# A change to a kernel

A Trainium2 kernel in raw Bass. Each change is traced through the code before it is run; then its result is given, and at the end why.

## The inputs

From the reference program:

~~~python
kernel_name = 'mk_cond_resid_d1_seqx_r4_3d6235'
_drawn_inputs = setup_inputs
def setup_inputs(seed: int=0):
    np.random.seed(seed)
    _w = jnp.asarray
    def _rec_inputs():
        import jax
        import jax.numpy as jnp
        _rk = jax.random.key(seed)
        x = -0.000125 + 0.9999 * jax.random.normal(jax.random.fold_in(_rk, 1), (64, 64, 1024), jnp.float32)
        _lenS = 64 - jax.random.randint(jax.random.fold_in(_rk, 7), (64,), 0, max(1, 64 // 4) + 1, jnp.int32)
        _lenS2 = 64 - jax.random.randint(jax.random.fold_in(_rk, 8), (64,), 0, max(1, 64 // 4) + 1, jnp.int32)
        itok_B_3_7 = jax.random.randint(jax.random.fold_in(_rk, 11), (64,), 3, 8, jnp.int32)
        return (x, itok_B_3_7)
    x, itok_B_3_7 = _rec_inputs()
    def _L0_cond_setup():
        import jax, jax.numpy as jnp
        import numpy as np
        RANK = 16
        ALPHA = 16.0
        SCALING = ALPHA / RANK
        N_ADAPTERS = 8
        IN_F = 1024
        OUT_F = 1024
        BATCH = 4
        SEQ = 512
        key = jax.random.key(seed)
        kx, ka, kb, ki = jax.random.split(key, 4)
        x = jax.random.normal(kx, (BATCH, SEQ, IN_F), dtype=jnp.float32)
        A = jax.random.normal(ka, (N_ADAPTERS, OUT_F, RANK), dtype=jnp.float32) * 0.02
        B = jax.random.normal(kb, (N_ADAPTERS, RANK, IN_F), dtype=jnp.float32) * 0.02
        adapter_ids = jax.random.randint(ki, (BATCH,), 0, N_ADAPTERS, dtype=jnp.int32)
        return {'x': x, 'A': A, 'B': B, 'adapter_ids': adapter_ids}
    _L0_cond_all = _L0_cond_setup()
    _L0_cond_in = {k: v for k, v in _L0_cond_all.items() if k in ('A', 'B')}
    del _L0_cond_all
    return {'x': x, 'itok_B_3_7': itok_B_3_7, 'L0_cond_A': _L0_cond_in['A'], 'L0_cond_B': _L0_cond_in['B']}
def setup_inputs(seed=0):
    import zlib
    import numpy as np
    out = dict(_drawn_inputs(seed))
    spreads = {}
    factors = {}
    for name, (base, spread) in spreads.items():
        noise = np.random.default_rng([zlib.crc32(name.encode()), seed]).standard_normal(out[name].shape)
        drawn = base * np.exp(spread * noise) if base else spread * noise
        out[name] = jnp.asarray(drawn.astype(out[name].dtype))
    for name, factor in factors.items():
        out[name] = (out[name] * factor).astype(out[name].dtype)
    return out
~~~

## The kernel

This version passes the check below.

~~~python
from contextlib import ExitStack
import numpy as np
import concourse.bass as bass
from concourse import mybir
def lora_kernel(nc: bass.Bass, x: bass.AP, ids: bass.AP, a_in: bass.AP, b_in: bass.AP, out: bass.AP):
    F32, F32R, I32 = mybir.dt.float32, mybir.dt.float32r, mybir.dt.int32
    ALU = mybir.AluOpType
    SEQS, SEQ, D = x.shape
    ADAPTERS, RANK, _ = b_in.shape
    P = 128
    CHUNKS = D // P
    PER_TILE = P // SEQ
    DUO_SEQS = 2 * PER_TILE
    DUOS = SEQS // DUO_SEQS
    TILES = 2 * DUOS
    BANK = 512
    HALF = CHUNKS // 2
    HALVES = D // BANK
    J = BANK // P
    QUAD = 2 * RANK
    K_UP = 4 * RANK
    UNITS = 4
    B_UNITS = 2
    A_BANKS = 4
    A_BY_ACT = (1, 3, 5, 7)
    A_BY_DVE = (0, 2, 4, 6)
    B_HOME, A_HOME, PARTS_HOME = TILES - 1, TILES - 2, TILES - 6
    B_OWN = CHUNKS * RANK
    rows = x.rearrange("s t d -> (s t) d").rearrange("(n p) d -> p n d", p=P)
    out_rows = out.rearrange("s t d -> (s t) d").rearrange("(n p) d -> p n d", p=P)
    LOADS = [(0, 1), (1, 2)] + [(t, t + 2) for t in range(2, TILES, 2)]
    LOAD_OF = {tile: n for n, (first, end) in enumerate(LOADS) for tile in range(first, end)}
    ctx = ExitStack()
    with ctx:
        def sb(name, shape, dt=F32):
            return ctx.enter_context(nc.sbuf_tensor(name, shape, dt))
        def pb(name, shape):
            return ctx.enter_context(nc.psum_tensor(name, shape, F32))
        def sem(name):
            return ctx.enter_context(nc.semaphore(name))
        x_all = sb("x_all", [P, TILES, D])
        id_row = sb("id_row", [1, SEQS], I32)
        b_table = sb("b_table", [P, ADAPTERS * B_OWN])
        a_table = sb("a_table", [P, ADAPTERS * BANK], F32R)
        ident = sb("ident", [P, P])
        x_t = [sb(f"x_t{i}", [P, CHUNKS, 2, P]) for i in range(2)]
        b_duo = [sb(f"b_duo{i}", [P, DUO_SEQS, CHUNKS, QUAD]) for i in range(2)]
        bx_parts = [sb(f"bx_parts{i}", [P, DUO_SEQS, P], F32R) for i in range(2)]
        a_duo = [sb(f"a_duo{i}", [P, DUO_SEQS, BANK], F32R) for i in range(2)]
        b_nat = x_all[:, B_HOME, :]
        a_nat = x_all[:, A_HOME, :].rearrange("p (a h j r) -> p a h j r", a=ADAPTERS, h=HALVES, j=J)
        a_parts = (x_all[:, PARTS_HOME:A_HOME, :].rearrange("p n d -> p (n d)")
                   .rearrange("p (a j h e t r) -> p a j h e t r", a=ADAPTERS, j=J, h=HALVES, e=2, t=2))
        t_bank = [pb(f"t_bank{i}", [P, BANK]) for i in range(2)]
        bx_bank = [pb(f"bx_bank{i}", [P, BANK]) for i in range(2)]
        y_banks = [pb(f"y_banks{i}", [P, D]) for i in range(2)]
        ids_loaded = sem("ids_loaded")
        a_loaded = sem("a_loaded")
        b_loaded = sem("b_loaded")
        x_loaded = [sem(f"x_loaded{n}") for n in range(len(LOADS))]
        stored = sem("stored")
        ident_steps = sem("ident_steps")
        parts_zeroed = sem("parts_zeroed")
        a_high_act = sem("a_high_act")
        a_high_dve = sem("a_high_dve")
        a_rest_dve = sem("a_rest_dve")
        a_rest_act = sem("a_rest_act")
        t_filled = sem("t_filled")
        t_copied = sem("t_copied")
        a_filled = sem("a_filled")
        a_copied_act = sem("a_copied_act")
        a_copied_dve = sem("a_copied_dve")
        a_gathered = sem("a_gathered")
        b_gathered = sem("b_gathered")
        bx_done = sem("bx_done")
        high_done = sem("high_done")
        rest_done = sem("rest_done")
        parts_done = sem("parts_done")
        y_filled = sem("y_filled")
        y_drained = sem("y_drained")
        block = ctx.enter_context(nc.Block())
        def a_bank(a):
            half = a % A_BANKS // 2
            return y_banks[a % 2][:, half * BANK:(half + 1) * BANK]
        def a_part(h, copy, part):
            return a_parts[:, :, :, h, copy, part, :]
        def a_rounded(h, copy, part):
            return a_part(h, copy, part).bitcast(F32R)
        def a_row(a):
            return a_table[:, a * BANK:(a + 1) * BANK]
        def own_tokens(duo, first_row, end_row):
            blocks = (bx_parts[duo % 2][first_row:end_row, :, :]
                      .rearrange("k (t s) (b n) -> k t (s b) n", t=2, b=PER_TILE))
            return blocks[:, :, 0::PER_TILE + 1, :]
        @block.sync
        def _(sp):
            sp.dma_start(a_nat.rearrange("p a h j r -> p a (h j r)"),
                         a_in.rearrange("a (p h j) r -> p a (h j r)", h=HALVES, j=J)).then_inc(a_loaded, 16)
            for n, (first, end) in enumerate(LOADS):
                if end > PARTS_HOME:
                    sp.wait_ge(a_filled, ADAPTERS)
                sp.dma_start(x_all[:, first:end, :], rows[:, first:end, :]).then_inc(x_loaded[n], 16)
            for tile in range(TILES):
                sp.wait_ge(y_drained, tile + 1)
                sp.dma_start(out_rows[:, tile, :], x_all[:, tile, :]).then_inc(stored, 16)
            sp.wait_ge(stored, 16 * TILES)
        @block.gpsimd
        def _(pool):
            nc.gpsimd.memset(ident[:, :], 0.0).then_inc(ident_steps, 1)
            pool.wait_ge(ident_steps, 1)
            nc.gpsimd.affine_select(out=ident[:, :], in_=ident[:, :], compare_op=ALU.not_equal, fill=1.0,
                                    base=0, pattern=[[-1, P]], channel_multiplier=1).then_inc(ident_steps, 1)
            for i in range(2):
                nc.gpsimd.memset(bx_parts[i][:, :, :].bitcast(F32), 0.0).then_inc(parts_zeroed, 1)
            pool.wait_ge(ids_loaded, 16)
            def adapters_of(duo):
                return nc.values_load_multi_w_load_instructions(
                    id_row[0:1, duo * DUO_SEQS:(duo + 1) * DUO_SEQS], engines=[pool.engine],
                    min_val=0, max_val=ADAPTERS - 1,
                    skip_runtime_bounds_check_because="the ids are indices of the adapters")[1]
            def gather_b(duo, adapters):
                if duo >= 2:
                    pool.wait_ge(bx_done, duo - 1)
                    pool.wait_ge(parts_done, duo - 1)
                for k in range(DUO_SEQS):
                    last = nc.gpsimd.tensor_copy(b_duo[duo % 2][:, k, :, :].rearrange("p c (e r) -> p c e r", e=2),
                                                 b_table[:, bass.ds(adapters[k] * B_OWN, B_OWN)]
                                                 .rearrange("p (c r) -> p c r", c=CHUNKS).unsqueeze(2)
                                                 .to_broadcast([P, CHUNKS, 2, RANK]))
                last.then_inc(b_gathered, 1)
            def gather_a(duo, adapters):
                if duo >= 2:
                    pool.wait_ge(y_filled, 2 * (duo - 1))
                    pool.wait_ge(parts_done, duo)
                for k in range(DUO_SEQS):
                    last = nc.gpsimd.tensor_copy(a_duo[duo % 2][:, k, :],
                                                 a_table[:, bass.ds(adapters[k] * BANK, BANK)])
                last.then_inc(a_gathered, 1)
            def double_parts(duo):
                pool.wait_ge(rest_done, duo + 1)
                pool.wait_ge(a_gathered, duo + 1)
                nc.gpsimd.tensor_copy(own_tokens(duo, K_UP, 2 * K_UP),
                                      own_tokens(duo, 0, K_UP)).then_inc(parts_done, 1)
            pool.wait_ge(t_copied, B_UNITS)
            here = adapters_of(0)
            gather_b(0, here)
            for duo in range(DUOS):
                if duo + 1 < DUOS:
                    after = adapters_of(duo + 1)
                    gather_b(duo + 1, after)
                if duo == 0:
                    pool.wait_ge(a_copied_act, len(A_BY_ACT))
                    pool.wait_ge(a_copied_dve, len(A_BY_DVE))
                gather_a(duo, here)
                double_parts(duo)
                here = after
        @block.tensor
        def _(pe):
            pe.wait_ge(ident_steps, 2)
            pe.wait_ge(b_loaded, 16)
            for unit in range(B_UNITS):
                for c in range(HALF):
                    last = nc.tensor.transpose(t_bank[unit][:, c * P:(c + 1) * P],
                                               b_nat[:, (unit * HALF + c) * P:(unit * HALF + c + 1) * P], ident[:, :])
                last.then_inc(t_filled, 1)
            def a_unit(a):
                if a == 0:
                    pe.wait_ge(a_high_act, HALVES)
                    pe.wait_ge(a_rest_act, 1)
                    pe.wait_ge(a_rest_dve, HALVES + 1)
                before = a - A_BANKS
                if before in A_BY_ACT:
                    pe.wait_ge(a_copied_act, A_BY_ACT.index(before) + 1)
                if before in A_BY_DVE:
                    pe.wait_ge(a_copied_dve, A_BY_DVE.index(before) + 1)
                filled = a_bank(a).rearrange("k (p j) -> k p j", j=J)
                for j in range(J):
                    part_rows = a_parts[:, a, j, :, :, :, :].rearrange("p h e t r -> p (h e t r)")
                    last = nc.tensor.transpose(filled[:, :, j], part_rows, ident[:, :])
                last.then_inc(a_filled, 1)
            def transpose_unit(duo, unit):
                tile, half = unit // 2, unit % 2
                pe.wait_ge(x_loaded[LOAD_OF[2 * duo + tile]], 16)
                pe.wait_ge(t_copied, B_UNITS + UNITS * duo + unit - 1)
                for c in range(HALF):
                    at = (half * HALF + c) * P
                    last = nc.tensor.transpose(t_bank[unit % 2][:, c * P:(c + 1) * P],
                                               x_all[:, 2 * duo + tile, at:at + P], ident[:, :])
                last.then_inc(t_filled, 1)
            def down(duo, first, end):
                if first == 0:
                    pe.wait_ge(b_gathered, duo + 1)
                    if duo >= 2:
                        pe.wait_ge(rest_done, duo - 1)
                pe.wait_ge(t_copied, B_UNITS + UNITS * duo + (3 if end <= HALF else 4))
                for c in range(first, end):
                    for k in range(DUO_SEQS):
                        tile, s = k // PER_TILE, k % PER_TILE
                        last = nc.tensor.matmul(bx_bank[duo % 2][k * QUAD:(k + 1) * QUAD, 0:SEQ],
                                                b_duo[duo % 2][:, k, c, :],
                                                x_t[duo % 2][:, c, tile, s * SEQ:(s + 1) * SEQ],
                                                start=(c == 0), stop=(c == CHUNKS - 1))
                if end == CHUNKS:
                    last.then_inc(bx_done, 1)
            def up(duo):
                pe.wait_ge(a_gathered, duo + 1)
                pe.wait_ge(parts_done, duo + 1)
                for tile in range(2):
                    if duo == 0:
                        pe.wait_ge(a_copied_act, len(A_BY_ACT))
                        pe.wait_ge(a_copied_dve, len(A_BY_DVE))
                    else:
                        pe.wait_ge(y_drained, 2 * (duo - 1) + tile + 1)
                    for s in range(PER_TILE):
                        for h in range(HALVES):
                            ranks = slice(h * K_UP, (h + 1) * K_UP)
                            k = tile * PER_TILE + s
                            last = nc.tensor.matmul(y_banks[tile][:, h * BANK:(h + 1) * BANK],
                                                    bx_parts[duo % 2][ranks, k, :], a_duo[duo % 2][ranks, k, :],
                                                    start=(s == 0), stop=(s == PER_TILE - 1))
                    last.then_inc(y_filled, 1)
            transpose_unit(0, 0)
            transpose_unit(0, 1)
            for a in range(A_BANKS):
                a_unit(a)
            transpose_unit(0, 2)
            transpose_unit(0, 3)
            for a in range(A_BANKS, ADAPTERS):
                a_unit(a)
            for duo in range(DUOS):
                if duo + 1 < DUOS:
                    transpose_unit(duo + 1, 0)
                    transpose_unit(duo + 1, 1)
                down(duo, 0, HALF)
                if duo + 1 < DUOS:
                    transpose_unit(duo + 1, 2)
                    transpose_unit(duo + 1, 3)
                down(duo, HALF, CHUNKS)
                if duo:
                    up(duo - 1)
            up(DUOS - 1)
        @block.scalar
        def _(act):
            act.dma_start(b_nat, b_in.rearrange("a r i -> (a r) i")).then_inc(b_loaded, 16)
            act.dma_start(id_row[:, :], ids.rearrange("(o s) -> o s", o=1)).then_inc(ids_loaded, 16)
            act.wait_ge(a_loaded, 16)
            for h in range(HALVES):
                nc.scalar.copy(a_rounded(h, 1, 0), a_nat[:, :, h, :, :]).then_inc(a_high_act, 1)
            act.wait_ge(a_rest_dve, 1)
            nc.scalar.copy(a_rounded(0, 1, 1), a_part(0, 0, 1)).then_inc(a_rest_act, 1)
            for unit in range(B_UNITS):
                act.wait_ge(t_filled, unit + 1)
                nc.scalar.copy(
                    b_table[:, :].rearrange("p (a c r) -> p c a r", a=ADAPTERS, c=CHUNKS)
                    [:, unit * HALF:(unit + 1) * HALF],
                    t_bank[unit][:, :].rearrange("p (c a r) -> p c a r", c=HALF, a=ADAPTERS)).then_inc(t_copied, 1)
            def copy_x(duo, unit):
                tile, half = unit // 2, unit % 2
                act.wait_ge(t_filled, B_UNITS + UNITS * duo + unit + 1)
                nc.scalar.copy(x_t[duo % 2][:, half * HALF:(half + 1) * HALF, tile, :],
                               t_bank[unit % 2][:, :].rearrange("p (c n) -> p c n", c=HALF)).then_inc(t_copied, 1)
            def copy_a(a):
                act.wait_ge(a_filled, a + 1)
                nc.scalar.copy(a_row(a), a_bank(a)).then_inc(a_copied_act, 1)
            def split_high(duo):
                act.wait_ge(bx_done, duo + 1)
                if duo < 2:
                    act.wait_ge(parts_zeroed, duo + 1)
                else:
                    act.wait_ge(y_filled, 2 * (duo - 1))
                for k in range(DUO_SEQS):
                    s = k % PER_TILE
                    last = nc.scalar.copy(bx_parts[duo % 2][0:QUAD, k, s * SEQ:(s + 1) * SEQ],
                                          bx_bank[duo % 2][k * QUAD:(k + 1) * QUAD, 0:SEQ])
                last.then_inc(high_done, 1)
            copy_x(0, 0)
            copy_x(0, 1)
            copy_a(A_BY_ACT[0])
            copy_a(A_BY_ACT[1])
            copy_x(0, 2)
            copy_x(0, 3)
            copy_a(A_BY_ACT[2])
            copy_a(A_BY_ACT[3])
            for duo in range(DUOS):
                if duo + 1 < DUOS:
                    for unit in range(UNITS):
                        copy_x(duo + 1, unit)
                split_high(duo)
        @block.vector
        def _(dve):
            dve.wait_ge(a_loaded, 16)
            for h in range(HALVES):
                nc.vector.tensor_copy(a_rounded(h, 0, 0), a_nat[:, :, h, :, :]).then_inc(a_high_dve, 1)
            for h in range(HALVES):
                dve.wait_ge(a_high_dve, h + 1)
                nc.vector.tensor_tensor(a_rounded(h, 0, 1), a_nat[:, :, h, :, :], a_part(h, 0, 0),
                                        ALU.subtract).then_inc(a_rest_dve, 1)
            dve.wait_ge(a_rest_dve, HALVES)
            nc.vector.tensor_copy(a_rounded(1, 1, 1), a_part(1, 0, 1)).then_inc(a_rest_dve, 1)
            for a in A_BY_DVE:
                dve.wait_ge(a_filled, a + 1)
                nc.vector.tensor_copy(a_row(a), a_bank(a)).then_inc(a_copied_dve, 1)
            def split_rest(duo):
                dve.wait_ge(high_done, duo + 1)
                for k in range(DUO_SEQS):
                    s = k % PER_TILE
                    cols = slice(s * SEQ, (s + 1) * SEQ)
                    last = nc.vector.tensor_tensor(bx_parts[duo % 2][QUAD:K_UP, k, cols],
                                                   bx_bank[duo % 2][k * QUAD:(k + 1) * QUAD, 0:SEQ],
                                                   bx_parts[duo % 2][0:QUAD, k, cols], ALU.subtract)
                last.then_inc(rest_done, 1)
            def add_x(duo, tile):
                dve.wait_ge(y_filled, 2 * duo + tile + 1)
                here = x_all[:, 2 * duo + tile, :].rearrange("n (p h j) -> n p h j", h=HALVES, j=J)
                product = y_banks[tile][:, :].rearrange("n (h p j) -> n p h j", h=HALVES, j=J)
                nc.vector.tensor_tensor(here, product, here, ALU.add).then_inc(y_drained, 1)
            split_rest(0)
            for duo in range(1, DUOS):
                add_x(duo - 1, 0)
                split_rest(duo)
                add_x(duo - 1, 1)
            add_x(DUOS - 1, 0)
            add_x(DUOS - 1, 1)
def kernel(x, itok_B_3_7, L0_cond_A, L0_cond_B):
    import concourse.bacc as bacc
    from concourse.bass_utils import run_bass_kernel_spmd
    nc = bacc.Bacc("TRN2", target_bir_lowering=False, num_devices=1)
    arrays, args = {}, []
    for name, a in (("x", x), ("ids", itok_B_3_7), ("A", L0_cond_A), ("B", L0_cond_B)):
        a = np.ascontiguousarray(a)
        arrays[f"in_{name}"] = a
        args.append(nc.dram_tensor(f"in_{name}", a.shape, mybir.dt.from_np(a.dtype), kind="ExternalInput").ap())
    out = nc.dram_tensor("out_y", x.shape, mybir.dt.float32, kind="ExternalOutput").ap()
    lora_kernel(nc, *args, out)
    return run_bass_kernel_spmd(nc, [arrays], core_ids=[0]).results[0]["out_y"]
~~~

## The check

Each version is built for the chip and then run in the instruction-level simulator with its race detector on. The run must end, and the outputs must be finite and agree with the reference within bounds. A version can fail by a data race, a semaphore race, a deadlock, NaN or inf, wrong values, a read of memory that it has not written, or a refusal by the build. The simulator fills memory that was never written with NaN and refuses most reads of bytes that still belong to an earlier tile.

## Change 1, to the kernel above

~~~diff
--- before.py
+++ after.py
@@ -24,8 +24,11 @@
     A_BANKS = 4
     A_BY_ACT = (1, 3, 5, 7)
     A_BY_DVE = (0, 2, 4, 6)
+    OWN_BY_POOL, OWN_BY_DVE = (0, 1, 2), 3
     B_HOME, A_HOME, PARTS_HOME = TILES - 1, TILES - 2, TILES - 6
     B_OWN = CHUNKS * RANK
+    WARM_UPS = 24
+    T_BANKS = 3
     rows = x.rearrange("s t d -> (s t) d").rearrange("(n p) d -> p n d", p=P)
     out_rows = out.rearrange("s t d -> (s t) d").rearrange("(n p) d -> p n d", p=P)
     LOADS = [(0, 1), (1, 2)] + [(t, t + 2) for t in range(2, TILES, 2)]
@@ -51,8 +54,8 @@
         a_nat = x_all[:, A_HOME, :].rearrange("p (a h j r) -> p a h j r", a=ADAPTERS, h=HALVES, j=J)
         a_parts = (x_all[:, PARTS_HOME:A_HOME, :].rearrange("p n d -> p (n d)")
                    .rearrange("p (a j h e t r) -> p a j h e t r", a=ADAPTERS, j=J, h=HALVES, e=2, t=2))
-        t_bank = [pb(f"t_bank{i}", [P, BANK]) for i in range(2)]
-        bx_bank = [pb(f"bx_bank{i}", [P, BANK]) for i in range(2)]
+        t_bank = [pb(f"t_bank{i}", [P, BANK]) for i in range(T_BANKS)]
+        bx_bank = pb("bx_bank", [P, BANK])
         y_banks = [pb(f"y_banks{i}", [P, D]) for i in range(2)]
         ids_loaded = sem("ids_loaded")
         a_loaded = sem("a_loaded")
@@ -70,7 +73,8 @@
         a_filled = sem("a_filled")
         a_copied_act = sem("a_copied_act")
         a_copied_dve = sem("a_copied_dve")
-        a_gathered = sem("a_gathered")
+        a_gathered_pool = sem("a_gathered_pool")
+        a_gathered_dve = sem("a_gathered_dve")
         b_gathered = sem("b_gathered")
         bx_done = sem("bx_done")
         high_done = sem("high_done")
@@ -88,6 +92,13 @@
             return a_part(h, copy, part).bitcast(F32R)
         def a_row(a):
             return a_table[:, a * BANK:(a + 1) * BANK]
+        def own_bx(duo, k):
+            bank = t_bank[(B_UNITS + UNITS * duo + 1) % T_BANKS] if duo == DUOS - 1 else bx_bank
+            return bank[k * QUAD:(k + 1) * QUAD, 0:SEQ]
+        def adapters_of(engine, first, end):
+            return nc.values_load_multi_w_load_instructions(
+                id_row[0:1, first:end], engines=[engine.engine], min_val=0, max_val=ADAPTERS - 1,
+                skip_runtime_bounds_check_because="the ids are indices of the adapters")[1]
         def own_tokens(duo, first_row, end_row):
             blocks = (bx_parts[duo % 2][first_row:end_row, :, :]
                       .rearrange("k (t s) (b n) -> k t (s b) n", t=2, b=PER_TILE))
@@ -113,50 +124,50 @@
             for i in range(2):
                 nc.gpsimd.memset(bx_parts[i][:, :, :].bitcast(F32), 0.0).then_inc(parts_zeroed, 1)
             pool.wait_ge(ids_loaded, 16)
-            def adapters_of(duo):
-                return nc.values_load_multi_w_load_instructions(
-                    id_row[0:1, duo * DUO_SEQS:(duo + 1) * DUO_SEQS], engines=[pool.engine],
-                    min_val=0, max_val=ADAPTERS - 1,
-                    skip_runtime_bounds_check_because="the ids are indices of the adapters")[1]
-            def gather_b(duo, adapters):
+            def gather_b(duo):
+                adapters = adapters_of(pool, duo * DUO_SEQS, (duo + 1) * DUO_SEQS)
                 if duo >= 2:
                     pool.wait_ge(bx_done, duo - 1)
-                    pool.wait_ge(parts_done, duo - 1)
                 for k in range(DUO_SEQS):
                     last = nc.gpsimd.tensor_copy(b_duo[duo % 2][:, k, :, :].rearrange("p c (e r) -> p c e r", e=2),
                                                  b_table[:, bass.ds(adapters[k] * B_OWN, B_OWN)]
                                                  .rearrange("p (c r) -> p c r", c=CHUNKS).unsqueeze(2)
                                                  .to_broadcast([P, CHUNKS, 2, RANK]))
                 last.then_inc(b_gathered, 1)
+                return adapters
             def gather_a(duo, adapters):
+                if duo >= 1:
+                    pool.wait_ge(parts_done, duo)
                 if duo >= 2:
                     pool.wait_ge(y_filled, 2 * (duo - 1))
-                    pool.wait_ge(parts_done, duo)
-                for k in range(DUO_SEQS):
+                for k in OWN_BY_POOL:
                     last = nc.gpsimd.tensor_copy(a_duo[duo % 2][:, k, :],
                                                  a_table[:, bass.ds(adapters[k] * BANK, BANK)])
-                last.then_inc(a_gathered, 1)
+                last.then_inc(a_gathered_pool, 1)
             def double_parts(duo):
+                pool.wait_ge(a_gathered_pool, duo + 1)
+                pool.wait_ge(b_gathered, min(duo + 3, DUOS))
                 pool.wait_ge(rest_done, duo + 1)
-                pool.wait_ge(a_gathered, duo + 1)
                 nc.gpsimd.tensor_copy(own_tokens(duo, K_UP, 2 * K_UP),
                                       own_tokens(duo, 0, K_UP)).then_inc(parts_done, 1)
             pool.wait_ge(t_copied, B_UNITS)
-            here = adapters_of(0)
-            gather_b(0, here)
+            here = gather_b(0)
+            after = gather_b(1)
+            pool.wait_ge(a_copied_act, len(A_BY_ACT))
+            pool.wait_ge(a_copied_dve, len(A_BY_DVE))
+            gather_a(0, here)
             for duo in range(DUOS):
+                here = after
+                if duo + 2 < DUOS:
+                    after = gather_b(duo + 2)
+                double_parts(duo)
                 if duo + 1 < DUOS:
-                    after = adapters_of(duo + 1)
-                    gather_b(duo + 1, after)
-                if duo == 0:
-                    pool.wait_ge(a_copied_act, len(A_BY_ACT))
-                    pool.wait_ge(a_copied_dve, len(A_BY_DVE))
-                gather_a(duo, here)
-                double_parts(duo)
-                here = after
+                    gather_a(duo + 1, here)
         @block.tensor
         def _(pe):
             pe.wait_ge(ident_steps, 2)
+            for _ in range(WARM_UPS):
+                nc.tensor.transpose(t_bank[0][:, 0:P], ident[:, :], ident[:, :])
             pe.wait_ge(b_loaded, 16)
             for unit in range(B_UNITS):
                 for c in range(HALF):
@@ -180,30 +191,30 @@
                 last.then_inc(a_filled, 1)
             def transpose_unit(duo, unit):
                 tile, half = unit // 2, unit % 2
+                filled = B_UNITS + UNITS * duo + unit
                 pe.wait_ge(x_loaded[LOAD_OF[2 * duo + tile]], 16)
-                pe.wait_ge(t_copied, B_UNITS + UNITS * duo + unit - 1)
+                if filled >= T_BANKS:
+                    pe.wait_ge(t_copied, filled - T_BANKS + 1)
                 for c in range(HALF):
                     at = (half * HALF + c) * P
-                    last = nc.tensor.transpose(t_bank[unit % 2][:, c * P:(c + 1) * P],
+                    last = nc.tensor.transpose(t_bank[filled % T_BANKS][:, c * P:(c + 1) * P],
                                                x_all[:, 2 * duo + tile, at:at + P], ident[:, :])
                 last.then_inc(t_filled, 1)
-            def down(duo, first, end):
-                if first == 0:
-                    pe.wait_ge(b_gathered, duo + 1)
-                    if duo >= 2:
-                        pe.wait_ge(rest_done, duo - 1)
-                pe.wait_ge(t_copied, B_UNITS + UNITS * duo + (3 if end <= HALF else 4))
-                for c in range(first, end):
+            def down(duo):
+                pe.wait_ge(b_gathered, duo + 1)
+                if 1 <= duo < DUOS - 1:
+                    pe.wait_ge(rest_done, duo)
+                pe.wait_ge(t_copied, B_UNITS + UNITS * (duo + 1))
+                for c in range(CHUNKS):
                     for k in range(DUO_SEQS):
                         tile, s = k // PER_TILE, k % PER_TILE
-                        last = nc.tensor.matmul(bx_bank[duo % 2][k * QUAD:(k + 1) * QUAD, 0:SEQ],
-                                                b_duo[duo % 2][:, k, c, :],
+                        last = nc.tensor.matmul(own_bx(duo, k), b_duo[duo % 2][:, k, c, :],
                                                 x_t[duo % 2][:, c, tile, s * SEQ:(s + 1) * SEQ],
                                                 start=(c == 0), stop=(c == CHUNKS - 1))
-                if end == CHUNKS:
-                    last.then_inc(bx_done, 1)
+                last.then_inc(bx_done, 1)
             def up(duo):
-                pe.wait_ge(a_gathered, duo + 1)
+                pe.wait_ge(a_gathered_pool, duo + 1)
+                pe.wait_ge(a_gathered_dve, duo + 1)
                 pe.wait_ge(parts_done, duo + 1)
                 for tile in range(2):
                     if duo == 0:
@@ -229,13 +240,9 @@
                 a_unit(a)
             for duo in range(DUOS):
                 if duo + 1 < DUOS:
-                    transpose_unit(duo + 1, 0)
-                    transpose_unit(duo + 1, 1)
-                down(duo, 0, HALF)
-                if duo + 1 < DUOS:
-                    transpose_unit(duo + 1, 2)
-                    transpose_unit(duo + 1, 3)
-                down(duo, HALF, CHUNKS)
+                    for unit in range(UNITS):
+                        transpose_unit(duo + 1, unit)
+                down(duo)
                 if duo:
                     up(duo - 1)
             up(DUOS - 1)
@@ -243,22 +250,23 @@
         def _(act):
             act.dma_start(b_nat, b_in.rearrange("a r i -> (a r) i")).then_inc(b_loaded, 16)
             act.dma_start(id_row[:, :], ids.rearrange("(o s) -> o s", o=1)).then_inc(ids_loaded, 16)
-            act.wait_ge(a_loaded, 16)
-            for h in range(HALVES):
-                nc.scalar.copy(a_rounded(h, 1, 0), a_nat[:, :, h, :, :]).then_inc(a_high_act, 1)
-            act.wait_ge(a_rest_dve, 1)
-            nc.scalar.copy(a_rounded(0, 1, 1), a_part(0, 0, 1)).then_inc(a_rest_act, 1)
             for unit in range(B_UNITS):
                 act.wait_ge(t_filled, unit + 1)
                 nc.scalar.copy(
                     b_table[:, :].rearrange("p (a c r) -> p c a r", a=ADAPTERS, c=CHUNKS)
                     [:, unit * HALF:(unit + 1) * HALF],
                     t_bank[unit][:, :].rearrange("p (c a r) -> p c a r", c=HALF, a=ADAPTERS)).then_inc(t_copied, 1)
+            act.wait_ge(a_loaded, 16)
+            for h in range(HALVES):
+                nc.scalar.copy(a_rounded(h, 1, 0), a_nat[:, :, h, :, :]).then_inc(a_high_act, 1)
+            act.wait_ge(a_rest_dve, 1)
+            nc.scalar.copy(a_rounded(0, 1, 1), a_part(0, 0, 1)).then_inc(a_rest_act, 1)
             def copy_x(duo, unit):
                 tile, half = unit // 2, unit % 2
                 act.wait_ge(t_filled, B_UNITS + UNITS * duo + unit + 1)
                 nc.scalar.copy(x_t[duo % 2][:, half * HALF:(half + 1) * HALF, tile, :],
-                               t_bank[unit % 2][:, :].rearrange("p (c n) -> p c n", c=HALF)).then_inc(t_copied, 1)
+                               t_bank[(B_UNITS + UNITS * duo + unit) % T_BANKS][:, :]
+                               .rearrange("p (c n) -> p c n", c=HALF)).then_inc(t_copied, 1)
             def copy_a(a):
                 act.wait_ge(a_filled, a + 1)
                 nc.scalar.copy(a_row(a), a_bank(a)).then_inc(a_copied_act, 1)
@@ -271,7 +279,7 @@
                 for k in range(DUO_SEQS):
                     s = k % PER_TILE
                     last = nc.scalar.copy(bx_parts[duo % 2][0:QUAD, k, s * SEQ:(s + 1) * SEQ],
-                                          bx_bank[duo % 2][k * QUAD:(k + 1) * QUAD, 0:SEQ])
+                                          own_bx(duo, k))
                 last.then_inc(high_done, 1)
             copy_x(0, 0)
             copy_x(0, 1)
@@ -306,7 +314,7 @@
                     s = k % PER_TILE
                     cols = slice(s * SEQ, (s + 1) * SEQ)
                     last = nc.vector.tensor_tensor(bx_parts[duo % 2][QUAD:K_UP, k, cols],
-                                                   bx_bank[duo % 2][k * QUAD:(k + 1) * QUAD, 0:SEQ],
+                                                   own_bx(duo, k),
                                                    bx_parts[duo % 2][0:QUAD, k, cols], ALU.subtract)
                 last.then_inc(rest_done, 1)
             def add_x(duo, tile):
@@ -314,11 +322,24 @@
                 here = x_all[:, 2 * duo + tile, :].rearrange("n (p h j) -> n p h j", h=HALVES, j=J)
                 product = y_banks[tile][:, :].rearrange("n (h p j) -> n p h j", h=HALVES, j=J)
                 nc.vector.tensor_tensor(here, product, here, ALU.add).then_inc(y_drained, 1)
-            split_rest(0)
-            for duo in range(1, DUOS):
-                add_x(duo - 1, 0)
+            def gather_a(duo):
+                k = duo * DUO_SEQS + OWN_BY_DVE
+                adapter = adapters_of(dve, k, k + 1)[0]
+                if duo >= 2:
+                    dve.wait_ge(y_filled, 2 * (duo - 1))
+                nc.vector.tensor_copy(a_duo[duo % 2][:, OWN_BY_DVE, :],
+                                      a_table[:, bass.ds(adapter * BANK, BANK)]).then_inc(a_gathered_dve, 1)
+            dve.wait_ge(ids_loaded, 16)
+            dve.wait_ge(a_copied_act, len(A_BY_ACT))
+            dve.wait_ge(a_copied_dve, len(A_BY_DVE))
+            gather_a(0)
+            for duo in range(DUOS):
                 split_rest(duo)
-                add_x(duo - 1, 1)
+                for tile in range(2):
+                    if duo:
+                        add_x(duo - 1, tile)
+                if duo + 1 < DUOS:
+                    gather_a(duo + 1)
             add_x(DUOS - 1, 0)
             add_x(DUOS - 1, 1)
 def kernel(x, itok_B_3_7, L0_cond_A, L0_cond_B):
~~~

### Trace

**1. The hunks.** P=128, DUO_SEQS=4, DUOS=16, TILES=32, QUAD=32, K_UP=64, PARTS_HOME=26.
- Constants: `OWN_BY_POOL`, `OWN_BY_DVE`, `WARM_UPS`, `T_BANKS = 3`.
- PSUM: three `t_bank`, one `bx_bank`.
- `a_gathered` splits into `a_gathered_pool` and `a_gathered_dve`.
- `own_bx`: duo 15 uses a `t_bank`; `adapters_of` takes an engine.
- Pool: `gather_b` loses its `parts_done` wait and runs two duos ahead; `gather_a` copies k=0..2; `double_parts` gains a `b_gathered` wait.
- PE: 24 warm-up transposes into `t_bank[0]`; bank `filled % 3`; `down` is whole; `up` waits on both gathers.
- ACT: the B copies precede the A copies; `copy_x` and `split_high` follow the new banks.
- DVE: `gather_a` for k=3, new loop order.

**2. PSUM space.** 3 + 1 + 2×2 = 8 banks, 8 × 2048 = 16384 bytes per partition, exactly the limit. SBUF is unchanged.

**3. Warm-ups.** They read `ident` after `ident_steps >= 2` and write `t_bank[0][:, 0:P]`, which the first B transpose overwrites. The Trainium skill, "TensorE: Matmul & The Clock Gate", states that matmuls start and end in program order. All are full-array transposes, and ACT first reads the bank after `t_filled >= 1`. Nothing overlaps.

**4. Bank ring.** Fill n uses bank n%3: B takes 0 and 1, `filled`=2 takes bank 2 without a wait (first use), 3 takes bank 0 after `t_copied >= 1`, 4 takes bank 1 after `>= 2`. Fill n waits n−2 copies, covering fill n−3. Fill 34 (duo 8, unit 0) waits 32, covering 31, bank 1 both. The last, 65, waits 63, covering 62. `copy_x` uses the same index.

**5. `bx_bank` single.** `down(d)`, 1≤d≤14, waits `rest_done >= d`; `split_rest(d-1)` waited `high_done >= d`, so ACT and DVE have both left the bank. `split_high(d)` reads after `bx_done >= d+1`. The four groups sit in quadrants k*32, each with its own `start`. For duo 15 the bank is (2+60+1)%3 = 0, last filled by fill 63; `t_copied >= 66` covers its copy, and no transpose follows. `split_rest(14)` meanwhile reads `bx_bank`, another bank.

**6. `x_t` reuse.** `copy_x(d+1)` overwrites `x_t[(d+1)%2]`, read by `down(d-1)`. It waits `t_filled` from transposes issued after `down(d-1)` on PE, which finish in program order. `down(d)` waits 2+4(d+1) copies: 6 for d=0, all of duo 0.

**7. `gather_b`.** `gather_b(d+2)` waits `bx_done >= d+1`: `down(d)` has finished with `b_duo[d%2]`. The earlier write, `gather_b(d)`, precedes `down(d)` through `b_gathered`. Is the removed `parts_done` wait missed? It orders no bytes of `b_duo`. It did separate `double_parts`, which moves partitions 0–63 to 64–127, from later Pool work, and `gather_a(d)`, which precedes `gather_b(d+2)` on Pool, now waits `parts_done >= d` for that. `b_table` is read after `t_copied >= 2`. The ids are loaded after `ids_loaded`. `here`/`after`: trip 0 gathers A for duo 1 with gather_b(1)'s values; trip 14 uses those of `gather_b(15)`, made in trip 13. The indices match.

**8. `a_duo` writers.** Pool's `gather_a(d)` and DVE's `gather_a(d)` write disjoint k. Both wait `y_filled >= 2(d-1)` for d≥2, so `up(d-2)` has read the buffer. Both read `a_table` after `a_copied_act >= 4` and `a_copied_dve >= 4`; for DVE the second is a same-engine wait, present. DVE waits `ids_loaded` before its register load. The DVE copy is SBUF to SBUF, F32R to F32R, with a register offset on the source's free dimension only. Whether the builder restricts register offsets on DVE, or runs short of registers with two live adapter sets on Pool, the Trainium skill does not say; two sets were live before as well, `here` and `after`.

**9. `bx_parts`.** `split_high(d)` waits `y_filled >= 2(d-1)`, so `up(d-2)` and, through `parts_done`, `double_parts(d-2)` are done. `double_parts(d)` waits `rest_done >= d+1`, which follows that chain, so rows 64–127 are free. `up(d)` waits `parts_done >= d+1`. The wait `b_gathered >= min(d+3,16)`: d=0 needs 3, issued gathers 0,1,2; d=13 needs 16, `gather_b(15)` just issued; d=14,15 need 16. All reachable.

**10. `y_banks` and `x_all`.** `up(d)` tile t waits `y_drained >= 2(d-1)+t+1`. DVE still drains tiles in order 0,1,2…, so count n means tile n−1. `add_x` updates `x_all` after `y_filled`, later on PE than that tile's transposes. Could ACT's A copies, now later, be overrun by the loads into tiles 26–31? Those loads wait `a_filled >= 8`, which follows `a_high_act >= 2`, `a_rest_act`, `a_rest_dve >= 3`, and the B transposes earlier on PE. That line closes it.

**11. Prologue deadlock?** ACT: B copies need only PE's B transposes; then the A copies need `a_loaded` and DVE's `a_rest_dve`, both independent. PE: fills 2 and 3 (needs `t_copied >= 1`), `a_unit` 0–3 (need ACT's A copies, which need of PE only the B transposes, earlier there), fills 4 and 5 needing 2 and 3 copies; the third is `copy_x(0,0)`, next on ACT. `a_unit(5)` needs `copy_a(1)`, `a_unit(7)` needs `copy_a(3)`, both before `copy_x(0,2)`. `copy_a(7)` needs `a_filled >= 8`, which needs nothing later on ACT. Fill 6 needs 4 copies. No cycle. Late loads need `a_filled`, reached here.

**12. Steady-state deadlock?** PE: T(d+1), `down(d)`, `up(d-1)`. ACT: `copy_x(d+1)`×4, `split_high(d)`. DVE: `split_rest(d)`, `add_x(d-1)`×2, `gather_a(d+1)`. Pool: `gather_b(d+2)`, `double_parts(d)`, `gather_a(d+1)`.
- T(d+1) units need copies of earlier fills; `copy_x(d+1,0)` sits behind `split_high(d-1)`, which needs `down(d-1)` and `up(d-3)`, both earlier on PE.
- `down(d)` needs `gather_b(d)` (Pool trip d−2, behind `gather_a(d-2)` needing `up(d-4)`), and `split_rest(d-1)`, behind `add_x(d-3)` and `gather_a(d-1)`, needing `up(d-3)`. Earlier on PE.
- `up(d-1)` needs `double_parts(d-1)`, behind `gather_b(d+1)` needing `down(d-1)`, and `split_rest(d-1)`; both `gather_a(d-1)`; and `add_x(d-2)`, behind `split_rest(d-1)`, needing `down(d-1)` and `up(d-2)`. All earlier.
- End: `up(14)` needs `split_rest(14)`, `add_x(13)`; `split_high(15)` needs `y_filled >= 28`, from `up(13)`. `up(15)` needs `add_x(14)`, behind `split_rest(15)`. `y_drained` reaches 32.

**13. Semaphores and neighbours.** Each new semaphore has one incrementing engine, one increment per duo. On Pool, `double_parts(d)` waits for all earlier `gather_a` and `gather_b` increments, `gather_a(d+1)` waits `parts_done >= d+1`, and increments of one semaphore are thereby separated by waits, apart from `gather_b` 0, 1, 2. Those carry different buffers for 0 and 1, and `gather_b(2)` follows `bx_done >= 1`; each core takes its share in queue order. On DVE, `split_rest` reads one PSUM and one SBUF input, so it is no two-quadrant SBUF pair; `gather_a` shares no bytes with `add_x` or `split_rest`.

**14. Forecast.** No race, cycle or unwritten read follows from the printed lines. The riskiest new accesses are the single `bx_bank`, closed by `pe.wait_ge(rest_done, duo)`, and duo 15's borrowed `t_bank[0]`, closed by `pe.wait_ge(t_copied, B_UNITS + UNITS * (duo + 1))`. The residual risk is the builder's handling of DVE's register-indexed copy. The version should pass.

Verdict before the run: it passes the check (chance of passing: 80 in 100).

### Result

The version passed the check. It also gave the right result on a Trainium2 chip.

## Why change 1 passed

A near version failed with a data race:

~~~text
PsumBankConflict: PSUM bank conflict (core 0): PE WRITE(bx_bank) and the earlier DVE READ(bx_bank) both use PSUM bank 3, partitions 0-31, and nothing orders them: the earlier instruction is DVE instruction #11 and engine PE is only synchronized with DVE instructions through #7.
Prior Instruction I-2690 : DVE TensorTensor wait:S[high_done]>=1 out=[dt.float32r@bx_parts0_set+16384:[[512, 32], [1, 64]]] in=[dt.float32@bx_bank_set:[[128, 32], [1, 64]], dt.float32r@bx_parts0_set:[[512, 32], [1, 64]]] op=AluOpType.subtract 
[cut]
~~~

From that version to this one:

~~~diff
--- before.py
+++ after.py
@@ -56,5 +56,5 @@
                    .rearrange("p (a j h e t r) -> p a j h e t r", a=ADAPTERS, j=J, h=HALVES, e=2, t=2))
         t_bank = [pb(f"t_bank{i}", [P, BANK]) for i in range(T_BANKS)]
-        bx_bank = pb("bx_bank", [P, 2, SEQ])
+        bx_bank = pb("bx_bank", [P, BANK])
         y_banks = [pb(f"y_banks{i}", [P, D]) for i in range(2)]
         ids_loaded = sem("ids_loaded")
@@ -94,5 +94,6 @@
             return a_table[:, a * BANK:(a + 1) * BANK]
         def own_bx(duo, k):
-            return bx_bank[k * QUAD:(k + 1) * QUAD, duo % 2, :]
+            bank = t_bank[(B_UNITS + UNITS * duo + 1) % T_BANKS] if duo == DUOS - 1 else bx_bank
+            return bank[k * QUAD:(k + 1) * QUAD, 0:SEQ]
         def adapters_of(engine, first, end):
             return nc.values_load_multi_w_load_instructions(
@@ -202,6 +203,6 @@
             def down(duo):
                 pe.wait_ge(b_gathered, duo + 1)
-                if duo >= 2:
-                    pe.wait_ge(rest_done, duo - 1)
+                if 1 <= duo < DUOS - 1:
+                    pe.wait_ge(rest_done, duo)
                 pe.wait_ge(t_copied, B_UNITS + UNITS * (duo + 1))
                 for c in range(CHUNKS):
~~~

The change reduces two `bx_bank` banks to one, so `down(duo)` writes the bank that ACT and DVE read for `duo - 1`. The line `if 1 <= duo < DUOS - 1: pe.wait_ge(rest_done, duo)` holds PE until `split_rest(duo - 1)` ends, and that follows `high_done >= duo`. Duo 15 skips the wait and writes `t_bank[0]` ((2+60+1)%3 = 0), which is free once `t_copied >= 66`.

The near version put both duos in one bank at different columns, `bx_bank[..., duo % 2, :]`, and waited `rest_done >= duo - 1` only for `duo >= 2`. So `down(1)` had no wait on `split_rest(0)`. The message names that read: I-2690, a DVE subtract waiting on `high_done>=1`, bank 3, partitions 0-31. The PE write is likely `down(1)` with k=0.

The deciding rule comes from the Trainium skill, "PSUM — Partial Sum Buffer": two engines on one bank and quadrant collide even at different addresses. The message agrees. The same `duo - 1` wait was safe in the original kernel because `bx_bank[duo % 2]` were two separate banks. The near version on a chip: not run.

The trace in hindsight. Step 5 decided it: it found `pe.wait_ge(rest_done, duo)` for the single `bx_bank`, and `t_copied >= 66` for duo 15's `t_bank[0]`.

Step 13 holds where it excepts `gather_b` 0, 1, 2: no wait covers the increment of `gather_b(1)` before `gather_b(2)`. The wait `bx_done >= 1` follows `down(0)`, which needs only `b_gathered >= 1`, and the `a_copied_act` and `a_copied_dve` waits before `gather_a(0)` do not concern `b_gathered`.

Step 8 left DVE's register-indexed copy and Pool's register use open as unknown builder behaviour. The build accepted both, and the chip run gave the right result.

To carry over. When a change merges PSUM buffers or packs them into one bank, check that each matmul group waits for every other engine's last read of that bank and quadrant from the previous trip. Different columns do not count as separate buffers.
